# A change to a kernel

A Trainium2 kernel in raw Bass. Each change is traced through the code before it is run; then its result is given, and at the end why.

## The inputs

From the reference program:

~~~python
kernel_name = 'mk_adj_preln_d2_adj_512_a20f2c'
_drawn_inputs = setup_inputs
def setup_inputs(seed: int = 0):
    np.random.seed(seed)
    _w = jnp.asarray
    def _rec_inputs():
        import jax
        import jax.numpy as jnp
        _gk = jax.random.key(seed)
        x = -0.0002928 + 1 * jax.random.normal(jax.random.fold_in(_gk, 1), (4096, 512), jnp.float32)
        _a = jax.random.bernoulli(jax.random.fold_in(_gk, 2), 0.00390625, (4096, 4096))
        _a = jnp.logical_or(_a, jnp.swapaxes(_a, -1, -2))
        _a = jnp.logical_or(_a, jnp.eye(4096, dtype=bool))
        _af = _a.astype(jnp.float32)
        _af = _af * jax.random.uniform(jax.random.fold_in(_gk, 3), (4096, 4096), jnp.float32, 0.05, 1)
        adj = _af
        return x, adj
    x, adj = _rec_inputs()
    def _L0_gnn_setup():
        import jax, jax.numpy as jnp
        import numpy as np
        N = 8192
        D = 512
        key = jax.random.key(seed)
        k_h, k_a, k_q, k_k, k_v = jax.random.split(key, 5)
        H = jax.random.normal(k_h, (N, D), dtype=jnp.float32)
        A = jax.random.uniform(k_a, (N, N), dtype=jnp.float32)
        W_Q = jax.random.uniform(k_q, (D, D), dtype=jnp.float32)
        W_K = jax.random.uniform(k_k, (D, D), dtype=jnp.float32)
        W_V = jax.random.uniform(k_v, (D, D), dtype=jnp.float32)
        return {'H': H, 'A': A, 'W_Q': W_Q, 'W_K': W_K, 'W_V': W_V}
    _L0_gnn_all = _L0_gnn_setup()
    _L0_gnn_in = {k: v for k, v in _L0_gnn_all.items() if k in ('W_Q', 'W_K', 'W_V', )}
    del _L0_gnn_all
    def _L1_gnn_setup():
        import jax, jax.numpy as jnp
        import numpy as np
        N, DIN, F, H = (4096, 512, 64, 8)
        EPS = float(np.finfo(np.float64).eps)
        key = jax.random.key(seed)
        ks = jax.random.split(key, 6)
        scale_k = (6.0 / (DIN + F)) ** 0.5
        scale_a = (6.0 / (F + 1)) ** 0.5
        return {'x': jax.random.normal(ks[0], (N, DIN), jnp.float32), 'adj': jax.random.normal(ks[1], (N, N), jnp.float32), 'kernels': jax.random.uniform(ks[2], (H, DIN, F), jnp.float32, -scale_k, scale_k), 'attn_self': jax.random.uniform(ks[3], (H, F), jnp.float32, -scale_a, scale_a), 'attn_neigh': jax.random.uniform(ks[4], (H, F), jnp.float32, -scale_a, scale_a), 'biases': jnp.zeros((H, F), jnp.float32)}
    _L1_gnn_all = _L1_gnn_setup()
    _L1_gnn_in = {k: v for k, v in _L1_gnn_all.items() if k in ('kernels', 'attn_self', 'attn_neigh', 'biases', )}
    del _L1_gnn_all
    return {
        "x": x,
        "adj": adj,
        "L0_gnn_W_Q": _L0_gnn_in["W_Q"],
        "L0_gnn_W_K": _L0_gnn_in["W_K"],
        "L0_gnn_W_V": _L0_gnn_in["W_V"],
        "L1_gnn_kernels": _L1_gnn_in["kernels"],
        "L1_gnn_attn_self": _L1_gnn_in["attn_self"],
        "L1_gnn_attn_neigh": _L1_gnn_in["attn_neigh"],
        "L1_gnn_biases": _L1_gnn_in["biases"],
    }
def setup_inputs(seed=0):
    import zlib
    import numpy as np
    out = dict(_drawn_inputs(seed))
    spreads = {'L1_gnn_biases': (0.0, 0.8)}
    factors = {'L0_gnn_W_Q': 8.0,
     'L0_gnn_W_K': 7.871,
     'L1_gnn_kernels': 8.0,
     'L1_gnn_attn_self': 8.0,
     'L1_gnn_attn_neigh': 8.0}
    for name, (base, spread) in spreads.items():
        noise = np.random.default_rng([zlib.crc32(name.encode()), seed]).standard_normal(out[name].shape)
        drawn = base * np.exp(spread * noise) if base else spread * noise
        out[name] = jnp.asarray(drawn.astype(out[name].dtype))
    for name, factor in factors.items():
        out[name] = (out[name] * factor).astype(out[name].dtype)
    return out
~~~

## The kernel

This version passes the check below. Parts that the changes do not touch are left out, as marked.

~~~python
from contextlib import ExitStack
import numpy as np
import concourse.bass as bass
from concourse import mybir
ALU = mybir.AluOpType
ACT = mybir.ActivationFunctionType
AX = mybir.AxisListType
F32 = mybir.dt.float32
F16 = mybir.dt.float16
P = 128
N, D = 4096, 512
HEADS, F = 8, 64
BLOCKS = N // P
DT = D // P
CHUNK = 512
CHUNKS = N // CHUNK
TPC = CHUNK // P
LN_EPS = 1e-5
SUM_EPS = float(np.finfo(np.float64).eps)
P_SCALE = 2.0 ** 15
G_TOP = 1024.0
G_LEAST = 1e-30
# ... lines 23 to 29 stand in the diff
        self.number = 2 * pair + offset
        self.parity = offset % 2
        self.pair = pair + offset // 2
def ge(eng, sem, value):
    if isinstance(value, int) and value <= 0:
        return
    eng.wait_ge(sem, value)
def hold(eng, held):
    eng.sem_inc(held, 1)
def pipeline(eng, step, lag):
    def static(j):
        step(lambda k: RowBlock(j // 2, j % 2 - k) if 0 <= j - k < BLOCKS else None)
    for j in range(4):
        static(j)
    with eng.Fori(2, BLOCKS // 2) as pair:
        for offset in range(2):
            step(lambda k: RowBlock(pair, offset - k))
    for j in range(BLOCKS, BLOCKS + lag):
        static(j)
def open_allocator(nc, stack, prefix):
    def sb(name, shape, dt=F32):
        return stack.enter_context(nc.sbuf_tensor(prefix + name, shape, dt))
    def ps(name, shape=(P, CHUNK)):
        return stack.enter_context(nc.psum_tensor(prefix + name, list(shape), F32))
    def sem(name):
        return stack.enter_context(nc.semaphore(prefix + name))
# ... lines 56 to 67 left out
        sb, ps, sem = open_allocator(nc, stack, "m_")
# ... lines 69 to 92 left out
def project_rows(nc, kind, ident, rows, weights, res):
    query = kind == QUERY
    with ExitStack() as stack:
        sb, ps, sem = open_allocator(nc, stack, kind[0] + "_")
        xin = sb("xin", [P, 2, D])
        stats = sb("stats", [P, 6])
        mv = sb("mv", [P, 2])
        var = sb("var", [P, 1])
        std = sb("std", [P, 1])
        r0 = sb("r0", [P, 1])
        vrr = sb("vrr", [P, 1])
        corr = sb("corr", [P, 1])
        rstd = sb("rstd", [P, 2])
# ... lines 106 to 112 stand in the diff
        var_ready, std_ready = sem("var_ready"), sem("std_ready")
        norm_ready, h_ready = sem("norm_ready"), sem("h_ready")
        hT_ready, hT_copied, y_ready = sem("hT_ready"), sem("hT_copied"), sem("y_ready")
        stored = [sem("stored0"), sem("stored1")]
        if query:
            gtop = sb("gtop", [P, 1])
            gunit = sb("gunit", [P, 1])
            ginv = sb("ginv", [P, 1])
            gs = sb("gs", [P, D])
            gT = sb("gT", [P, 2, 2, D], F16)
            psG = ps("psG")
            g_step = sem("g_step")
            gs_ready, gT_ready = sem("gs_ready"), sem("gT_ready")
            gT_high, gT_low = sem("gT_high"), sem("gT_low")
            hT_high, hT_low = sem("hT_high"), sem("hT_low")
            h_high, h_low = sem("h_high"), sem("h_low")
        else:
            asn = sb("asn", [P, 2, D])
            fx = sb("fx", [P, 2, GROUPS, FX])
# ... lines 132 to 138 stand in the diff
        block = stack.enter_context(nc.Block())
        x_rows = rows.rearrange("(b p) d -> b p d", p=P)
        @block.sync
        def _(sp):
            if not query:
                sp.dma_start(weights, res["w_dram"].rearrange("(t p) n -> p t n", p=P)).then_inc(w_loaded, 16)
                for i, name in enumerate(("attn_self", "attn_neigh")):
                    sp.dma_start(asn[:, i, :], res[name].partition_broadcast(P)).then_inc(w_loaded, 16)
            def step(at):
                b = at(0)
                ge(sp, h_ready, b.number - 1)
                sp.dma_start(xin[:, b.parity, :], x_rows[b.number]).then_inc(x_loaded[b.parity], 16)
            pipeline(sp, step, 0)
# ... lines 152 to 161 stand in the diff
                        ge(act, h_low, b.number - 1)
# ... lines 163 to 240 stand in the diff
                pool.wait_ge(s, 16 * BLOCKS // 2)
            if not query:
                pool.wait_ge(sT_copied, 2)
                pool.dma_start(res["s_dram"].rearrange("(i q) m -> q i m", i=2), sT[:, :, :]).then_inc(s_stored, 16)
                pool.wait_ge(s_stored, 16)
# ... lines 246 to 324 stand in the diff
        wv = sb("wv", [P, DT, D])
        adj = sb("adj", [P, N])
        scores = sb("scores", [P, N])
        pT_hi = sb("pT_hi", [P, N], F16)
        pT_lo = sb("pT_lo", [P, N], F16)
        gT = sb("gT", [P, 2, 2, D], F16)
        row_scale = sb("row_scale", [P, 2])
        maxes = sb("maxes", [P, CHUNKS])
        neg_max = sb("neg_max", [P, 2])
        sums = sb("sums", [P, 2])
        recip = sb("recip", [P, 1])
# ... lines 336 to 340 left out
        psT = [ps("psT0"), ps("psT1")]
        psU, psV, psY = ps("psU"), ps("psV"), ps("psY")
        wv_loaded, x_loaded, x1_stored = sem("wv_loaded"), sem("x_loaded"), sem("x1_stored")
        adj_loaded = [sem(f"adj_loaded{q}") for q in range(CHUNKS // 2)]
# ... lines 345 to 349 left out
        u_ready, recip_ready, mean_ready = sem("u_ready"), sem("recip_ready"), sem("mean_ready")
        meanT_ready, meanT_copied = sem("meanT_ready"), sem("meanT_copied")
        y_ready, x1_ready = sem("y_ready"), sem("x1_ready")
        held, held_store = sem("held"), sem("held_store")
# ... lines 354 to 360 left out
            def step(at):
                b = at(0)
                ge(sp, scores_ready, CHUNKS * (b.number - 1))
                sp.dma_start(gT[:, b.parity, :, :], res["g_dram"][b.number]).then_inc(g_loaded[b.parity], 16)
                for q in range(CHUNKS // 2):
                    ge(sp, scores_taken, CHUNKS * (b.number - 1) + 2 * q + 2)
                    cols = slice(2 * q * CHUNK, (2 * q + 2) * CHUNK)
                    sp.dma_start(adj[:, cols], adj_rows[b.number, :, cols]).then_inc(adj_loaded[q], 16)
# ... lines 369 to 371 left out
            def step(at):
                a = at(2)
                if a:
                    ge(pool, x1_ready, a.number)
                    pool.wait_ge(mean_ready, a.number + 1)
                    hold(pool, held_store)
                    pool.dma_start(x_in[:, :], x_rows[a.number]).then_inc(x_loaded, 16)
                    pool.wait_ge(x1_ready, a.number + 1)
                    hold(pool, held_store)
                    pool.dma_start(x1_rows[a.number], x1_out[:, :]).then_inc(x1_stored, 16)
# ... lines 382 to 439 left out
            def step(at):
                b, a, z = at(0), at(1), at(2)
                for c in range(CHUNKS):
                    if a:
                        act.wait_ge(pT_ready, CHUNKS * a.number + c + 1)
                        act.activation(pT_hi[:, c * CHUNK:(c + 1) * CHUNK], psT[c % 2][:, :], ACT.Copy,
                                       scale=P_SCALE).then_inc(pT_high, 1)
                    if z and c == 1:
                        act.wait_ge(meanT_ready, z.number + 1)
                        act.activation(mean_hT[:, :], psV[:, :], ACT.Copy).then_inc(meanT_copied, 1)
                if b:
                    act.wait_ge(neg_ready, b.number + 1)
                    act.activation(scores[:, :], scores[:, :], ACT.Exp, bias=neg_max[:, b.parity:b.parity + 1],
                                   accum_out=sums[:, b.parity:b.parity + 1]).then_inc(exp_ready, 1)
            pipeline(act, step, 2)
        @block.vector
        def _(dve):
            def step(at):
# ... lines 458 to 460 left out
                    dve.tensor_copy(row_scale[:, b.parity:b.parity + 1], res["row_scale"][:, bass.ds(b.number, 1)]
                                    ).then_inc(scale_ready, 1)
                    dve.wait_ge(scale_ready, b.number + 1)
                for c in range(CHUNKS):
# ... lines 465 to 480 left out
                    if z and c == 3:
# ... lines 482 to 484 left out
                        dve.tensor_tensor(x1_out[:, :], psY[:, :], x_in[:, :], ALU.add).then_inc(x1_ready, 1)
                if b:
                    dve.wait_ge(scores_taken, CHUNKS * (b.number + 1))
                    dve.tensor_reduce(neg_max[:, b.parity:b.parity + 1], maxes[:, :], AX.X, ALU.max,
                                      negate=True).then_inc(neg_ready, 1)
                if a:
                    dve.wait_ge(exp_ready, a.number + 1)
                    dve.reciprocal(recip[:, :], sums[:, a.parity:a.parity + 1]).then_inc(recip_ready, 1)
                    dve.wait_ge(recip_ready, a.number + 1)
                    dve.wait_ge(u_ready, a.number + 1)
                    ge(dve, meanT_ready, a.number)
                    dve.tensor_scalar(mean_h[:, :], psU[:, :], recip[:, :], 1.0 / P_SCALE, ALU.mult, ALU.mult
# ... lines 497 to 503 stand in the diff
    ACT_HEADS = 2
    VEC_HEADS = GH - ACT_HEADS
    LEAD = 2
# ... lines 507 to 528 stand in the diff
        squared, pool_squared, exped, masked = sem("squared"), sem("pool_squared"), sem("exped"), sem("masked")
        w_used = sem("w_used")
        outT_copied, nat_ready, nat_taken = sem("outT_copied"), sem("nat_ready"), sem("nat_taken")
        eps_added, recip_ready, biased, y_ready = sem("eps_added"), sem("recip_ready"), sem("biased"), sem("y_ready")
        y_stored = sem("y_stored")
        block = stack.enter_context(nc.Block())
        adjT_view = res["adjT"].rearrange("(b p) (c m) -> b c p m", p=P, m=MC)
        s_view = res["s_dram"].rearrange("(g h b) m -> g h (b m)", g=GROUPS, h=GH)
        x1_view = res["x1_dram"].rearrange("(c t p) (g d) -> c g p t d", t=MT, p=P, g=GROUPS)
        y_view = res["out"].rearrange("(c t p) (g d) -> c g p t d", t=MT, p=P, g=GROUPS)
# ... lines 539 to 602 stand in the diff
                                   bias=fx[:, slot, GH * F + a:GH * F + a + 1]).then_inc(squared, 1)
# ... lines 604 to 708 stand in the diff
                            pe.matmul(psO[pair][half][F * i:F * i + F, :], fx[:, slot, F * a:F * a + F],
                                      w[:, slot, a, half * CHUNK:(half + 1) * CHUNK],
                                      start=False, stop=False, skip_group_check=True)
                for half in range(HALVES):
                    for a in range(GH):
                        mm = pe.matmul(psR[half][32 * a:32 * a + 32, :], ones[:, :],
# ... lines 715 to 732 stand in the diff
    fx_dram = nc.dram_tensor("fx_dram", [BLOCKS, P, GROUPS, FX], F32).ap()
    s_dram = nc.dram_tensor("s_dram", [HEADS * BLOCKS, P], F32).ap()
    with nc.sbuf_tensor("ident", [P, P], F32) as ident:
        make_identity(nc, ident)
        with ExitStack() as stack:
            def resident(name, shape, dt):
                return stack.enter_context(nc.sbuf_tensor(name, shape, dt))
            res = {"x": x, "adj": adj, "w_v": wv, "g_dram": g_dram, "x1_dram": x1_dram,
# ... lines 741 to 744 left out
            with nc.sbuf_tensor("m_sb", [P, DT, D], F32) as m_sb, nc.semaphore("row_scale_ready") as ready:
# ... lines 746 to 749 left out
        with nc.sbuf_tensor("wk1_sb", [P, DT, D], F32) as wk1_sb:
# ... lines 751 to 774 left out
~~~

## The check

Each version is built for the chip and then run in the instruction-level simulator with its race detector on. The run must end, and the outputs must be finite and agree with the reference within bounds. A version can fail by a data race, a semaphore race, a deadlock, NaN or inf, wrong values, a read of memory that it has not written, or a refusal by the build. The simulator fills memory that was never written with NaN and refuses most reads of bytes that still belong to an earlier tile.

## Change 1, to the kernel above

~~~diff
--- before.py
+++ after.py
@@ -23,7 +23,7 @@
 GROUPS = 2
 GH = HEADS // GROUPS
 MC = 1024
-FX = GH * F + 2 * GH
+FX = GH * F + GH
 QUERY, GRAPH = "query", "graph"
 class RowBlock:
     def __init__(self, pair, offset):
@@ -106,7 +106,8 @@
         shift = sb("shift", [P, 2])
         h = sb("h", [P, 2, D])
         hT = sb("hT", [P, 2, D])
-        psT, psY = ps("psT"), ps("psY")
+        psT = [ps("psT0"), ps("psT1")]
+        psY = [ps("psY0"), ps("psY1")]
         x_loaded = [sem("x_loaded0"), sem("x_loaded1")]
         w_loaded = sem("w_loaded")
         dve_stat = sem("dve_stat")
@@ -132,7 +133,7 @@
             s_all = sb("s_all", [P, HEADS, BLOCKS])
             sT = sb("sT", [P, 2, P])
             prod = sb("prod", [P, 2, D])
-            feats_copied, prod_ready, sn_ready = sem("feats_copied"), sem("prod_ready"), sem("sn_ready")
+            feats_copied, prod_ready, s_ready = sem("feats_copied"), sem("prod_ready"), sem("s_ready")
             record_ready = sem("record_ready")
             sT_ready, sT_copied, s_stored = sem("sT_ready"), sem("sT_copied"), sem("s_stored")
         held, held_store = sem("held"), sem("held_store")
@@ -152,10 +153,23 @@
         @block.scalar
         def _(act):
             def step(at):
-                b, a = at(0), at(1)
+                b, a, z = at(0), at(1), at(2)
                 if b:
                     act.wait_ge(var_ready, b.number + 1)
                     act.activation(std[:, :], var[:, :], ACT.Sqrt).then_inc(std_ready, 1)
+                if a:
+                    act.wait_ge(hT_ready, a.number + 1)
+                    ge(act, y_ready, a.number - 1)
+                    if query:
+                        ge(act, hT_low, a.number - 1)
+                    act.activation(hT[:, a.parity, :], psT[a.parity][:, :], ACT.Copy).then_inc(hT_copied, 1)
+                if z and not query:
+                    act.wait_ge(y_ready, z.number + 1)
+                    ge(act, stored[z.parity], 16 * z.pair)
+                    act.activation(fx[:, z.parity, :, 0:GH * F],
+                                   psY[z.parity][:, :].rearrange("p (g f) -> p g f", g=GROUPS),
+                                   ACT.Copy).then_inc(feats_copied, 1)
+                if b:
                     act.wait_ge(norm_ready, b.number + 1)
                     ge(act, hT_ready, b.number - 1)
                     if query:
@@ -163,78 +177,69 @@
                     act.activation(h[:, b.parity, :], xin[:, b.parity, :], ACT.Relu,
                                    bias=shift[:, b.parity:b.parity + 1],
                                    scale=rstd[:, b.parity:b.parity + 1]).then_inc(h_ready, 1)
-                    act.wait_ge(hT_ready, b.number + 1)
-                    ge(act, y_ready, b.number - 1)
-                    if query:
-                        ge(act, hT_low, b.number - 1)
-                    act.activation(hT[:, b.parity, :], psT[:, :], ACT.Copy).then_inc(hT_copied, 1)
-                if a and query:
-                    act.wait_ge(gT_ready, a.number + 1)
-                    ge(act, stored[a.parity], 16 * a.pair)
-                    act.activation(gT[:, a.parity, 0, :], psG[:, :], ACT.Copy).then_inc(gT_high, 1)
-                if a and not query:
-                    act.wait_ge(y_ready, a.number + 1)
-                    ge(act, stored[a.parity], 16 * a.pair)
-                    act.activation(fx[:, a.parity, :, 0:GH * F], psY[:, :].rearrange("p (g f) -> p g f", g=GROUPS),
-                                   ACT.Copy).then_inc(feats_copied, 1)
-            pipeline(act, step, 1)
+                if z and query:
+                    act.wait_ge(gT_ready, z.number + 1)
+                    ge(act, stored[z.parity], 16 * z.pair)
+                    act.activation(gT[:, z.parity, 0, :], psG[:, :], ACT.Copy).then_inc(gT_high, 1)
+            pipeline(act, step, 2)
             if not query:
+                act.wait_ge(sT_ready, 2)
                 for half in range(2):
-                    act.wait_ge(sT_ready, 2)
-                    act.activation(sT[:, half, :], psT[:, half * P:(half + 1) * P], ACT.Copy).then_inc(sT_copied, 1)
+                    act.activation(sT[:, half, :], psT[0][:, half * P:(half + 1) * P], ACT.Copy).then_inc(sT_copied, 1)
         @block.tensor
         def _(pe):
             ge(pe, w_loaded, 0 if query else 48)
             def step(at):
-                b, a = at(0), at(1)
-                if b:
-                    pe.wait_ge(h_ready, b.number + 1)
-                    ge(pe, hT_copied, b.number)
+                a, z = at(1), at(2)
+                if a:
+                    pe.wait_ge(h_ready, a.number + 1)
+                    ge(pe, hT_copied, a.number - 1)
                     for t in range(DT):
-                        mm = pe.transpose(psT[:, t * P:(t + 1) * P], h[:, b.parity, t * P:(t + 1) * P], ident[:, :])
+                        mm = pe.transpose(psT[a.parity][:, t * P:(t + 1) * P], h[:, a.parity, t * P:(t + 1) * P],
+                                          ident[:, :])
                     mm.then_inc(hT_ready, 1)
-                if a and query:
-                    pe.wait_ge(gs_ready, a.number + 1)
-                    ge(pe, gT_low, a.number)
+                if z and query:
+                    pe.wait_ge(gs_ready, z.number + 1)
+                    ge(pe, gT_low, z.number)
                     for t in range(DT):
                         mm = pe.transpose(psG[:, t * P:(t + 1) * P], gs[:, t * P:(t + 1) * P], ident[:, :])
                     mm.then_inc(gT_ready, 1)
-                if b:
-                    pe.wait_ge(hT_copied, b.number + 1)
-                    ge(pe, gs_ready if query else feats_copied, b.number)
+                if a:
+                    pe.wait_ge(hT_copied, a.number + 1)
+                    ge(pe, gs_ready if query else feats_copied, a.number - 1)
                     for t in range(DT):
-                        mm = pe.matmul(psY[:, :], hT[:, b.parity, t * P:(t + 1) * P], weights[:, t, :],
+                        mm = pe.matmul(psY[a.parity][:, :], hT[:, a.parity, t * P:(t + 1) * P], weights[:, t, :],
                                        start=(t == 0), stop=(t == DT - 1))
                     mm.then_inc(y_ready, 1)
-            pipeline(pe, step, 1)
+            pipeline(pe, step, 2)
             if not query:
-                pe.wait_ge(sn_ready, 2 * BLOCKS)
+                pe.wait_ge(s_ready, BLOCKS)
                 pe.wait_ge(hT_copied, BLOCKS)
                 s_cols = s_all[:, :, :].rearrange("p h b -> p (h b)")
                 for half in range(2):
-                    pe.transpose(psT[:, half * P:(half + 1) * P], s_cols[:, half * P:(half + 1) * P],
+                    pe.transpose(psT[0][:, half * P:(half + 1) * P], s_cols[:, half * P:(half + 1) * P],
                                  ident[:, :]).then_inc(sT_ready, 1)
         @block.gpsimd
         def _(pool):
             def step(at):
-                b, a = at(0), at(1)
-                if b and query:
-                    pool.wait_ge(h_ready, b.number + 1)
-                    pool.tensor_copy(res["h_hi"][:, b.number, :], h[:, b.parity, :]).then_inc(h_high, 1)
-                    pool.wait_ge(h_high, b.number + 1)
-                    pool.tensor_tensor(res["h_lo"][:, b.number, :], h[:, b.parity, :],
-                                       res["h_hi"][:, b.number, :], ALU.subtract).then_inc(h_low, 1)
+                a, z = at(1), at(2)
                 if a and query:
-                    pool.wait_ge(gT_low, a.number + 1)
-                    pool.wait_ge(gT_high, a.number + 1)
+                    pool.wait_ge(h_ready, a.number + 1)
+                    pool.tensor_copy(res["h_hi"][:, a.number, :], h[:, a.parity, :]).then_inc(h_high, 1)
+                    pool.wait_ge(h_high, a.number + 1)
+                    pool.tensor_tensor(res["h_lo"][:, a.number, :], h[:, a.parity, :],
+                                       res["h_hi"][:, a.number, :], ALU.subtract).then_inc(h_low, 1)
+                if z and query:
+                    pool.wait_ge(gT_low, z.number + 1)
+                    pool.wait_ge(gT_high, z.number + 1)
                     hold(pool, held_store)
-                    pool.dma_start(res["g_dram"][a.number], gT[:, a.parity, :, :]).then_inc(stored[a.parity], 16)
-                if a and not query:
-                    pool.wait_ge(feats_copied, a.number + 1)
-                    pool.wait_ge(record_ready, a.number + 1)
+                    pool.dma_start(res["g_dram"][z.number], gT[:, z.parity, :, :]).then_inc(stored[z.parity], 16)
+                if z and not query:
+                    pool.wait_ge(feats_copied, z.number + 1)
+                    pool.wait_ge(record_ready, z.number + 1)
                     hold(pool, held_store)
-                    pool.dma_start(res["fx_dram"][a.number], fx[:, a.parity, :, :]).then_inc(stored[a.parity], 16)
-            pipeline(pool, step, 1)
+                    pool.dma_start(res["fx_dram"][z.number], fx[:, z.parity, :, :]).then_inc(stored[z.parity], 16)
+            pipeline(pool, step, 2)
             if query:
                 pool.wait_ge(h_low, BLOCKS)
             for s in stored:
@@ -246,79 +251,91 @@
         @block.vector
         def _(dve):
             SMALL = 6
-            def step(at):
-                b, a = at(0), at(1)
+            def variance(b):
+                n = b.number
+                dve.wait_ge(x_loaded[b.parity], 16 * (b.pair + 1))
+                dve.bn_stats(stats[:, :], xin[:, b.parity, :]).then_inc(dve_stat, 1)
+                dve.wait_ge(dve_stat, SMALL * n + 1)
+                hold(dve, held)
+                dve.bn_aggr(mv[:, :], stats[:, :]).then_inc(dve_stat, 1)
+                dve.wait_ge(dve_stat, SMALL * n + 2)
+                dve.tensor_scalar(var[:, :], mv[:, 1:2], LN_EPS, None, ALU.add).then_inc(var_ready, 1)
+            def norm(b):
+                n = b.number
+                dve.wait_ge(std_ready, n + 1)
+                dve.reciprocal(r0[:, :], std[:, :]).then_inc(dve_stat, 1)
+                dve.wait_ge(dve_stat, SMALL * n + 3)
+                dve.scalar_tensor_tensor(out=vrr[:, :], in0=r0[:, :], scalar=var[:, :], in1=r0[:, :],
+                                         op0=ALU.mult, op1=ALU.mult).then_inc(dve_stat, 1)
+                dve.wait_ge(dve_stat, SMALL * n + 4)
+                dve.tensor_scalar(corr[:, :], vrr[:, :], -0.5, 1.5, ALU.mult, ALU.add).then_inc(dve_stat, 1)
+                dve.wait_ge(dve_stat, SMALL * n + 5)
+                dve.tensor_tensor(rstd[:, b.parity:b.parity + 1], r0[:, :], corr[:, :], ALU.mult).then_inc(dve_stat, 1)
+                dve.wait_ge(dve_stat, SMALL * n + 6)
+                dve.scalar_tensor_tensor(out=shift[:, b.parity:b.parity + 1], in0=mv[:, 0:1], scalar=-1.0,
+                                         in1=rstd[:, b.parity:b.parity + 1],
+                                         op0=ALU.mult, op1=ALU.mult).then_inc(norm_ready, 1)
+            def scale_g(z):
+                n = z.number
+                dve.wait_ge(y_ready, n + 1)
+                ge(dve, gs_ready, n)
+                dve.tensor_reduce(gtop[:, :], psY[z.parity][:, :], AX.X, ALU.max,
+                                  apply_absolute_value=True).then_inc(g_step, 1)
+                dve.wait_ge(g_step, 3 * n + 1)
+                dve.tensor_scalar(gunit[:, :], gtop[:, :], G_LEAST, 1.0 / G_TOP, ALU.max, ALU.mult).then_inc(g_step, 1)
+                dve.wait_ge(g_step, 3 * n + 2)
+                dve.tensor_scalar(res["row_scale"][:, bass.ds(n, 1)], gunit[:, :], float(D) ** -0.5, None, ALU.mult)\
+                   .then_inc(res["row_scale_ready"], 1)
+                dve.reciprocal(ginv[:, :], gunit[:, :]).then_inc(g_step, 1)
+                dve.wait_ge(g_step, 3 * n + 3)
+                ge(dve, gT_ready, n)
+                dve.tensor_scalar(gs[:, :], psY[z.parity][:, :], ginv[:, :], None, ALU.mult).then_inc(gs_ready, 1)
+            def split_hT(a):
+                n = a.number
+                dve.wait_ge(hT_copied, n + 1)
+                src = hT[:, a.parity, :].rearrange("p (t q) -> p t q", t=DT)
+                dve.tensor_copy(res["hT_hi"][:, :, n, :], src).then_inc(hT_high, 1)
+                dve.wait_ge(hT_high, n + 1)
+                dve.tensor_tensor(res["hT_lo"][:, :, n, :], src, res["hT_hi"][:, :, n, :],
+                                  ALU.subtract).then_inc(hT_low, 1)
+            def split_g(z):
+                dve.wait_ge(gT_high, z.number + 1)
+                dve.tensor_tensor(gT[:, z.parity, 1, :], psG[:, :], gT[:, z.parity, 0, :],
+                                  ALU.subtract).then_inc(gT_low, 1)
+            def attention_terms(z):
+                n = z.number
+                if isinstance(n, int) and n == 0:
+                    dve.wait_ge(w_loaded, 48)
+                dve.wait_ge(feats_copied, n + 1)
+                ge(dve, s_ready, n)
+                ge(dve, record_ready, n)
+                for i in range(2):
+                    dve.tensor_tensor(prod[:, i, :].rearrange("p (g f) -> p g f", g=GROUPS),
+                                      fx[:, z.parity, :, 0:GH * F],
+                                      asn[:, i, :].rearrange("p (g f) -> p g f", g=GROUPS),
+                                      ALU.mult).then_inc(prod_ready, 1)
+                dve.wait_ge(prod_ready, 2 * n + 1)
+                dve.tensor_reduce(s_all[:, :, n], prod[:, 0, :].rearrange("p (h f) -> p h f", h=HEADS),
+                                  AX.X, ALU.add).then_inc(s_ready, 1)
+                dve.wait_ge(prod_ready, 2 * n + 2)
+                dve.tensor_reduce(fx[:, z.parity, :, GH * F:FX],
+                                  prod[:, 1, :].rearrange("p (g h f) -> p g h f", g=GROUPS, h=GH),
+                                  AX.X, ALU.add, negate=True).then_inc(record_ready, 1)
+            def step(at):
+                b, a, z = at(0), at(1), at(2)
                 if b:
-                    n = b.number
-                    dve.wait_ge(x_loaded[b.parity], 16 * (b.pair + 1))
-                    dve.bn_stats(stats[:, :], xin[:, b.parity, :]).then_inc(dve_stat, 1)
-                    dve.wait_ge(dve_stat, SMALL * n + 1)
-                    hold(dve, held)
-                    dve.bn_aggr(mv[:, :], stats[:, :]).then_inc(dve_stat, 1)
-                    dve.wait_ge(dve_stat, SMALL * n + 2)
-                    dve.tensor_scalar(var[:, :], mv[:, 1:2], LN_EPS, None, ALU.add).then_inc(var_ready, 1)
-                    dve.wait_ge(std_ready, n + 1)
-                    dve.reciprocal(r0[:, :], std[:, :]).then_inc(dve_stat, 1)
-                    dve.wait_ge(dve_stat, SMALL * n + 3)
-                    dve.scalar_tensor_tensor(out=vrr[:, :], in0=r0[:, :], scalar=var[:, :], in1=r0[:, :],
-                                             op0=ALU.mult, op1=ALU.mult).then_inc(dve_stat, 1)
-                    dve.wait_ge(dve_stat, SMALL * n + 4)
-                    dve.tensor_scalar(corr[:, :], vrr[:, :], -0.5, 1.5, ALU.mult, ALU.add).then_inc(dve_stat, 1)
-                    dve.wait_ge(dve_stat, SMALL * n + 5)
-                    dve.tensor_tensor(rstd[:, b.parity:b.parity + 1], r0[:, :], corr[:, :], ALU.mult).then_inc(dve_stat, 1)
-                    dve.wait_ge(dve_stat, SMALL * n + 6)
-                    dve.scalar_tensor_tensor(out=shift[:, b.parity:b.parity + 1], in0=mv[:, 0:1], scalar=-1.0,
-                                             in1=rstd[:, b.parity:b.parity + 1],
-                                             op0=ALU.mult, op1=ALU.mult).then_inc(norm_ready, 1)
+                    variance(b)
+                if z and query:
+                    scale_g(z)
+                if b:
+                    norm(b)
+                if z and not query:
+                    attention_terms(z)
                 if a and query:
-                    n = a.number
-                    dve.wait_ge(y_ready, n + 1)
-                    ge(dve, gs_ready, n)
-                    dve.tensor_reduce(gtop[:, :], psY[:, :], AX.X, ALU.max,
-                                      apply_absolute_value=True).then_inc(g_step, 1)
-                    dve.wait_ge(g_step, 3 * n + 1)
-                    dve.tensor_scalar(gunit[:, :], gtop[:, :], G_LEAST, 1.0 / G_TOP, ALU.max, ALU.mult).then_inc(g_step, 1)
-                    dve.wait_ge(g_step, 3 * n + 2)
-                    dve.tensor_scalar(res["row_scale"][:, bass.ds(n, 1)], gunit[:, :], float(D) ** -0.5, None, ALU.mult)\
-                       .then_inc(res["row_scale_ready"], 1)
-                    dve.reciprocal(ginv[:, :], gunit[:, :]).then_inc(g_step, 1)
-                    dve.wait_ge(g_step, 3 * n + 3)
-                    ge(dve, gT_ready, n)
-                    dve.tensor_scalar(gs[:, :], psY[:, :], ginv[:, :], None, ALU.mult).then_inc(gs_ready, 1)
-                if b and query:
-                    n = b.number
-                    dve.wait_ge(hT_copied, n + 1)
-                    src = hT[:, b.parity, :].rearrange("p (t q) -> p t q", t=DT)
-                    dve.tensor_copy(res["hT_hi"][:, :, n, :], src).then_inc(hT_high, 1)
-                    dve.wait_ge(hT_high, n + 1)
-                    dve.tensor_tensor(res["hT_lo"][:, :, n, :], src, res["hT_hi"][:, :, n, :],
-                                      ALU.subtract).then_inc(hT_low, 1)
-                if a and query:
-                    n = a.number
-                    dve.wait_ge(gT_high, n + 1)
-                    dve.tensor_tensor(gT[:, a.parity, 1, :], psG[:, :], gT[:, a.parity, 0, :],
-                                      ALU.subtract).then_inc(gT_low, 1)
-                if a and not query:
-                    n = a.number
-                    if isinstance(n, int) and n == 0:
-                        dve.wait_ge(w_loaded, 48)
-                    dve.wait_ge(feats_copied, n + 1)
-                    feats = fx[:, a.parity, :, 0:GH * F]
-                    for i in range(2):
-                        dve.tensor_tensor(prod[:, i, :].rearrange("p (g f) -> p g f", g=GROUPS), feats,
-                                          asn[:, i, :].rearrange("p (g f) -> p g f", g=GROUPS),
-                                          ALU.mult).then_inc(prod_ready, 1)
-                    dve.wait_ge(prod_ready, 2 * n + 1)
-                    dve.tensor_reduce(s_all[:, :, n], prod[:, 0, :].rearrange("p (h f) -> p h f", h=HEADS),
-                                      AX.X, ALU.add).then_inc(sn_ready, 1)
-                    dve.wait_ge(prod_ready, 2 * n + 2)
-                    dve.tensor_reduce(fx[:, a.parity, :, GH * F + GH:FX],
-                                      prod[:, 1, :].rearrange("p (g h f) -> p g h f", g=GROUPS, h=GH),
-                                      AX.X, ALU.add).then_inc(sn_ready, 1)
-                    dve.wait_ge(sn_ready, 2 * n + 2)
-                    dve.tensor_scalar(fx[:, a.parity, :, GH * F:GH * F + GH],
-                                      fx[:, a.parity, :, GH * F + GH:FX], -1.0, None, ALU.mult).then_inc(record_ready, 1)
-            pipeline(dve, step, 1)
+                    split_hT(a)
+                if z and query:
+                    split_g(z)
+            pipeline(dve, step, 2)
 def attend(nc, ident, res):
     with ExitStack() as stack:
         sb, ps, sem = open_allocator(nc, stack, "a_")
@@ -497,7 +514,8 @@
                                       ).then_inc(mean_ready, 1)
             pipeline(dve, step, 2)
 def aggregate(nc, ident, res):
-    KS = 4
+    KS = 8
+    AS = 4
     MT = MC // P
     HALVES = MC // CHUNK
     PAIRS = GH // 2
@@ -507,22 +525,22 @@
     FAR = 1e19
     with ExitStack() as stack:
         sb, ps, sem = open_allocator(nc, stack, "w_")
-        adjT = sb("adjT", [P, KS, MC])
-        far = sb("far", [P, MC])
+        far = sb("far", [P, AS, MC])
         fx = sb("fx", [P, KS, FX])
         s_rows = sb("s_rows", [P, 2, GH, MC])
         w = sb("w", [P, KS, GH, MC])
-        zeros = sb("zeros", [P, CHUNK], F16)
+        zeros = sb("zeros", [P, P], F16)
         ones = sb("ones", [P, 32])
         bias = sb("bias", [P, HEADS * F])
         outT = sb("outT", [P, PAIRS + 1, MC])
-        x1 = sb("x1", [P, MT, GH * F])
         y = sb("y", [P, MT, GH * F])
+        x1 = outT[:, 0:PAIRS, :].rearrange("p a m -> p (a m)").rearrange("p (t d) -> p t d", t=MT)
         recip = sb("recip", [P, MT, GH])
         psO = [[ps(f"psO{p}{half}") for half in range(HALVES)] for p in range(PAIRS)]
         psR = [ps(f"psR{half}") for half in range(HALVES)]
         psN = [ps("psN0"), ps("psN1")]
-        k_loaded = [sem(f"k_loaded{i}") for i in range(KS)]
+        adj_loaded = [sem(f"adj_loaded{i}") for i in range(AS)]
+        fx_loaded = [sem(f"fx_loaded{i}") for i in range(KS)]
         s_loaded, bias_loaded, x1_loaded = sem("s_loaded"), sem("bias_loaded"), sem("x1_loaded")
         const_ready = sem("const_ready")
         far_ready, diff_ready = sem("far_ready"), sem("diff_ready")
@@ -539,64 +557,56 @@
         BANKS = (PAIRS + 1) * HALVES
         PARTS = GROUPS * (N // MC)
         TURNS = BLOCKS // KS
-        def sweep(eng, step, first=None, middle=None, late=None):
-            def turn_of(o, c, group, turn):
+        LOAD_AT, ADD_AT = 3, 6
+        def nothing(*_):
+            pass
+        def sweep(eng, step, tile=nothing, first=nothing, late=nothing, last=nothing):
+            def turn_of(o, c, group, turn, behind=nothing):
                 for slot in range(KS):
                     u = TURNS * o + turn
                     step(o, c, group, KS * turn + slot, slot, u, KS * u + slot)
+                    behind(slot)
             def part(c, group):
                 o = GROUPS * c + group
-                if first:
-                    first(o, c, group)
-                with eng.Fori(0, TURNS // 2) as turn:
+                first(o, c, group)
+                with eng.Fori(0, TURNS - 2) as turn:
                     turn_of(o, c, group, turn)
-                if middle:
-                    middle(o, c, group)
-                with eng.Fori(TURNS // 2, TURNS - 1) as turn:
-                    turn_of(o, c, group, turn)
-                if late:
-                    late(o, c, group)
-                turn_of(o, c, group, TURNS - 1)
-            for group in range(GROUPS):
-                part(0, group)
-            with eng.Fori(1, N // MC) as c:
-                for group in range(GROUPS):
-                    part(c, group)
-        def exists(q):
-            return not isinstance(q, int) or q >= 0
+                before = not isinstance(o, int) or o > 0
+                turn_of(o, c, group, TURNS - 2, lambda t: tile(o - 1, t) if before else None)
+                turn_of(o, c, group, TURNS - 1,
+                        lambda slot: late(o - 1, c - 1 + group, 1 - group, slot) if before else None)
+                if before:
+                    last(o - 1, c - 1 + group, 1 - group)
+            part(0, 0)
+            with eng.Fori(0, N // MC - 1) as c:
+                part(c, 1)
+                part(c + 1, 0)
+            part(N // MC - 1, 1)
         @block.sync
         def _(sp):
             sp.dma_start(bias[:, :], res["biases"].partition_broadcast(P)).then_inc(bias_loaded, 16)
-            def store_y(q, c, group):
-                sp.wait_ge(y_ready, q + 1)
-                sp.dma_start(y_view[c, group], y[:, :, :]).then_inc(y_stored, 16)
-            def load_x1(q, c, group):
-                ge(sp, y_ready, q)
+            def load_x1(q, c, group, slot=LOAD_AT):
+                if slot != LOAD_AT:
+                    return
+                sp.wait_ge(nat_ready, MT * (q + 1))
                 sp.dma_start(x1[:, :, :], x1_view[c, group]).then_inc(x1_loaded, 16)
             def first(o, c, group):
-                if exists(o - 2):
+                if not (isinstance(o, int) and o < 2):
                     sp.wait_ge(w_used, KS + BLOCKS * (o - 1))
                 sp.dma_start(s_rows[:, group, :, :],
                              s_view[group, :, bass.ds(c * MC, MC)].partition_broadcast(P)).then_inc(s_loaded, 16)
             def step(o, c, group, k, slot, u, g):
+                sp.wait_ge(masked, g + 1)
+                sp.dma_start(far[:, slot % AS, :], adjT_view[k, c]).then_inc(adj_loaded[slot % AS], 16)
                 sp.wait_ge(w_used, g + 1)
-                sp.dma_start(adjT[:, slot, :], adjT_view[k, c]).then_inc(k_loaded[slot], 16)
-                sp.dma_start(fx[:, slot, :], res["fx_dram"][k, :, group, :]).then_inc(k_loaded[slot], 16)
-            def middle(o, c, group):
-                if exists(o - 2):
-                    store_y(o - 2, c - 1, group)
-                if exists(o - 1):
-                    load_x1(o - 1, c - 1 + group, 1 - group)
-            sweep(sp, step, first, middle)
-            store_y(PARTS - 2, N // MC - 1, 0)
+                sp.dma_start(fx[:, slot, :], res["fx_dram"][k, :, group, :]).then_inc(fx_loaded[slot], 16)
+            sweep(sp, step, first=first, late=load_x1)
             load_x1(PARTS - 1, N // MC - 1, 1)
-            store_y(PARTS - 1, N // MC - 1, 1)
-            sp.wait_ge(y_stored, 16 * PARTS)
         @block.scalar
         def _(act):
             def step(o, c, group, k, slot, u, g):
                 act.wait_ge(s_loaded, 16 * (o + 1))
-                act.wait_ge(k_loaded[slot], 32 * (u + 1))
+                act.wait_ge(fx_loaded[slot], 16 * (u + 1))
                 act.wait_ge(w_used, g + 1)
                 for a in range(ACT_HEADS):
                     act.activation(w[:, slot, a, :], s_rows[:, group, a, :], ACT.Square,
@@ -604,105 +614,112 @@
                 act.wait_ge(squared, ACT_HEADS * (g + 1))
                 act.wait_ge(pool_squared, g + 1)
                 act.activation(w[:, slot, :, :], w[:, slot, :, :], ACT.Exp, scale=-1.0).then_inc(exped, 1)
-            sweep(act, step)
+            def store_y(q, c, group):
+                act.wait_ge(y_ready, q + 2)
+                act.dma_start(y_view[c, group], y[:, :, :]).then_inc(y_stored, 16)
+            sweep(act, step, last=store_y)
+            store_y(PARTS - 1, N // MC - 1, 1)
+            act.wait_ge(y_stored, 16 * (PARTS + 1))
         @block.gpsimd
         def _(pool):
+            pool.sem_inc(w_used, KS)
+            pool.sem_inc(masked, AS)
+            pool.sem_inc(nat_taken, 2)
+            pool.sem_inc(y_stored, 16)
+            pool.sem_inc(y_ready, 1)
             pool.memset(zeros[:, :], 0.0).then_inc(const_ready, 1)
             pool.memset(ones[:, :], 1.0).then_inc(const_ready, 1)
-            pool.wait_ge(bias_loaded, 16)
             def step(o, c, group, k, slot, u, g):
                 pool.wait_ge(diff_ready, VEC_HEADS * (g + 1))
                 half = w[:, slot, ACT_HEADS:GH, :]
                 pool.tensor_tensor(half, half, half, ALU.mult).then_inc(pool_squared, 1)
-            def add_bias(q, group):
-                pool.wait_ge(nat_taken, MT * (q + 1))
-                columns = bias[:, group * GH * F:(group + 1) * GH * F]
-                pool.tensor_tensor(y[:, :, :], y[:, :, :], columns.unsqueeze(1).broadcast_to([P, MT, GH * F]),
-                                   ALU.add).then_inc(biased, 1)
-            def late(o, c, group):
-                if exists(o - 1):
-                    add_bias(o - 1, 1 - group)
-            sweep(pool, step, late=late)
-            add_bias(PARTS - 1, 1)
+            sweep(pool, step)
         @block.vector
         def _(dve):
             def differ(o, group, slot, u, g):
                 dve.wait_ge(s_loaded, 16 * (o + 1))
-                dve.wait_ge(k_loaded[slot], 32 * (u + 1))
-                ge(dve, diff_ready, VEC_HEADS * g)
-                dve.tensor_scalar(far[:, :], adjT[:, slot, :], 0.0, FAR, ALU.is_le, ALU.mult).then_inc(far_ready, 1)
+                dve.wait_ge(adj_loaded[slot % AS], 16 * (KS // AS * u + slot // AS + 1))
+                here = far[:, slot % AS, :]
+                dve.tensor_scalar(here, here, 0.0, FAR, ALU.is_le, ALU.mult).then_inc(far_ready, 1)
+                dve.wait_ge(fx_loaded[slot], 16 * (u + 1))
                 dve.wait_ge(w_used, g + 1)
                 dve.wait_ge(far_ready, g + 1)
                 for a in range(ACT_HEADS, GH):
                     dve.scalar_tensor_tensor(out=w[:, slot, a, :], in0=s_rows[:, group, a, :],
-                                             scalar=fx[:, slot, GH * F + a:GH * F + a + 1], in1=far[:, :],
+                                             scalar=fx[:, slot, GH * F + a:GH * F + a + 1], in1=here,
                                              op0=ALU.add, op1=ALU.add).then_inc(diff_ready, 1)
             def mask(slot, g):
                 dve.wait_ge(exped, g + 1)
                 dve.scalar_tensor_tensor(out=w[:, slot, 0:ACT_HEADS, :],
-                                         in0=adjT[:, slot, :].unsqueeze(1).broadcast_to([P, ACT_HEADS, MC]), scalar=0.0,
-                                         in1=w[:, slot, 0:ACT_HEADS, :], op0=ALU.is_gt, op1=ALU.mult).then_inc(masked, 1)
+                                         in0=far[:, slot % AS, :].unsqueeze(1).broadcast_to([P, ACT_HEADS, MC]),
+                                         scalar=0.0, in1=w[:, slot, 0:ACT_HEADS, :],
+                                         op0=ALU.is_equal, op1=ALU.mult).then_inc(masked, 1)
             def step(o, c, group, k, slot, u, g):
+                ahead = (slot + LEAD) % KS, u + (slot + LEAD) // KS, g + LEAD
                 if not (isinstance(k, int) and k + LEAD >= BLOCKS):
-                    ahead = slot + LEAD
-                    differ(o, group, ahead % KS, u + ahead // KS, g + LEAD)
+                    differ(o, group, *ahead)
+                elif not (isinstance(o, int) and o == PARTS - 1):
+                    differ(o + 1, 1 - group, *ahead)
                 mask(slot, g)
             def copy_out(q):
                 dve.wait_ge(w_used, KS + BLOCKS * (q + 1))
-                ge(dve, nat_ready, MT * q)
+                dve.wait_ge(y_ready, q + 1)
                 for i, banks in enumerate(psO + [psR]):
                     for half in range(HALVES):
                         dve.tensor_copy(outT[:, i, half * CHUNK:(half + 1) * CHUNK], banks[half][:, :]
                                         ).then_inc(outT_copied, 1)
-            def normalise(q):
-                ge(dve, y_stored, 16 * q)
-                for t in range(MT):
-                    nat = psN[t % 2]
-                    n = MT * q + t
-                    dve.wait_ge(nat_ready, n + 1)
-                    sums = nat[:, PAIRS * P:(PAIRS + 1) * P].rearrange("p (a r) -> p a r", a=GH)[:, :, 0]
-                    dve.tensor_scalar(recip[:, t, :], sums, SUM_EPS, None, ALU.add).then_inc(eps_added, 1)
-                    dve.wait_ge(eps_added, n + 1)
-                    dve.reciprocal(recip[:, t, :], recip[:, t, :]).then_inc(recip_ready, 1)
-                    dve.wait_ge(recip_ready, n + 1)
-                    dve.tensor_tensor(y[:, t, :].rearrange("p (a f) -> p a f", a=GH),
-                                      nat[:, 0:PAIRS * P].rearrange("p (a f) -> p a f", a=GH),
-                                      recip[:, t, :].unsqueeze(2).broadcast_to([P, GH, F]), ALU.mult
-                                      ).then_inc(nat_taken, 1)
-            def add_x1(q):
+            def normalise(q, t):
+                if t == 0:
+                    dve.wait_ge(y_stored, 16 * (q + 1))
+                nat = psN[t % 2]
+                n = MT * q + t
+                dve.wait_ge(nat_ready, n + 1)
+                sums = nat[:, PAIRS * P:(PAIRS + 1) * P].rearrange("p (a r) -> p a r", a=GH)[:, :, 0]
+                dve.tensor_scalar(recip[:, t, :], sums, SUM_EPS, None, ALU.add).then_inc(eps_added, 1)
+                dve.wait_ge(eps_added, n + 1)
+                dve.reciprocal(recip[:, t, :], recip[:, t, :]).then_inc(recip_ready, 1)
+                dve.wait_ge(recip_ready, n + 1)
+                dve.tensor_tensor(y[:, t, :].rearrange("p (a f) -> p a f", a=GH),
+                                  nat[:, 0:PAIRS * P].rearrange("p (a f) -> p a f", a=GH),
+                                  recip[:, t, :].unsqueeze(2).broadcast_to([P, GH, F]), ALU.mult
+                                  ).then_inc(nat_taken, 1)
+            def add_x1(q, c, group, slot=ADD_AT):
+                if slot != ADD_AT:
+                    return
+                dve.wait_ge(nat_taken, 2 + MT * (q + 1))
+                columns = bias[:, group * GH * F:(group + 1) * GH * F]
+                dve.tensor_tensor(y[:, :, :], y[:, :, :], columns.unsqueeze(1).broadcast_to([P, MT, GH * F]),
+                                  ALU.add).then_inc(biased, 1)
                 dve.wait_ge(biased, q + 1)
                 dve.wait_ge(x1_loaded, 16 * (q + 1))
                 dve.scalar_tensor_tensor(out=y[:, :, :], in0=y[:, :, :], scalar=0.0, in1=x1[:, :, :],
                                          op0=ALU.max, op1=ALU.add).then_inc(y_ready, 1)
             def first(o, c, group):
-                for slot in range(LEAD):
-                    differ(o, group, slot, TURNS * o, BLOCKS * o + slot)
-                if exists(o - 1):
+                if isinstance(o, int) and o == 0:
+                    for slot in range(LEAD):
+                        differ(o, group, slot, 0, slot)
+                else:
                     copy_out(o - 1)
-                if exists(o - 2):
-                    add_x1(o - 2)
-            def middle(o, c, group):
-                if exists(o - 1):
-                    normalise(o - 1)
-            sweep(dve, step, first, middle)
+            dve.wait_ge(bias_loaded, 16)
+            sweep(dve, step, tile=normalise, first=first, late=add_x1)
             copy_out(PARTS - 1)
-            add_x1(PARTS - 2)
-            normalise(PARTS - 1)
-            add_x1(PARTS - 1)
+            for t in range(MT):
+                normalise(PARTS - 1, t)
+            add_x1(PARTS - 1, N // MC - 1, 1)
         @block.tensor
         def _(pe):
-            pe.sem_inc(w_used, KS)
             pe.wait_ge(const_ready, 2)
             def first(o, c, group):
                 ge(pe, outT_copied, BANKS * o)
                 for bank in psO[0] + psO[1] + psR:
-                    pe.matmul(bank[:, :], zeros[:, 0:P], zeros[:, :], start=True, stop=False, skip_group_check=True)
+                    pe.matmul(bank[:, :].rearrange("p (i q) -> p i q", q=P), zeros[:, :],
+                              zeros[:, :].unsqueeze(1).broadcast_to([P, CHUNK // P, P]), start=True, stop=False, skip_group_check=True)
             def step(o, c, group, k, slot, u, g):
                 for pair in reversed(range(PAIRS)):
                     if pair:
                         pe.wait_ge(exped, g + 1)
                     else:
-                        pe.wait_ge(masked, g + 1)
+                        pe.wait_ge(masked, AS + g + 1)
                     for half in range(HALVES):
                         for i in range(2):
                             a = 2 * pair + i
@@ -715,18 +732,16 @@
                                        w[:, slot, a, half * CHUNK:(half + 1) * CHUNK],
                                        start=False, stop=False, skip_group_check=True)
                 mm.then_inc(w_used, 1)
-            def turn_back(q):
-                pe.wait_ge(outT_copied, BANKS * (q + 1))
-                for t in range(MT):
-                    ge(pe, nat_taken, MT * q + t - 1)
-                    for i in range(PAIRS + 1):
-                        mm = pe.transpose(psN[t % 2][:, i * P:(i + 1) * P], outT[:, i, t * P:(t + 1) * P], ident[:, :])
-                    mm.then_inc(nat_ready, 1)
-            def middle(o, c, group):
-                if exists(o - 1):
-                    turn_back(o - 1)
-            sweep(pe, step, first, middle)
-            turn_back(PARTS - 1)
+            def turn_back(q, t):
+                if t == 0:
+                    pe.wait_ge(outT_copied, BANKS * (q + 1))
+                pe.wait_ge(nat_taken, MT * q + t + 1)
+                for i in range(PAIRS + 1):
+                    mm = pe.transpose(psN[t % 2][:, i * P:(i + 1) * P], outT[:, i, t * P:(t + 1) * P], ident[:, :])
+                mm.then_inc(nat_ready, 1)
+            sweep(pe, step, tile=turn_back, first=first)
+            for t in range(MT):
+                turn_back(PARTS - 1, t)
 def program(nc, x, adj, adjT, wqT, wkT, wv, wk1, attn_self, attn_neigh, biases, out):
     g_dram = nc.dram_tensor("g_dram", [BLOCKS, P, 2, D], F16).ap()
     x1_dram = nc.dram_tensor("x1_dram", [N, D], F32).ap()
~~~

### Trace

1. The hunks in order.
- `FX` falls from 264 to 260 floats.
- `project_rows`: `psT`, `psY` become two banks each; `sn_ready` becomes `s_ready`; scalar, tensor, gpsimd and vector bodies become a three-stage pipeline with lag 2; only the negated neighbour term is kept in `fx`.
- `aggregate`: `KS` 8, `AS` 4; `adjT` is removed and `far` becomes a ring of 4; `x1` aliases `outT[:, 0:2]`; `zeros` shrinks to [P,128]; `k_loaded` splits into `adj_loaded` and `fx_loaded`; `sweep` is reshaped; initial credits move to gpsimd `sem_inc`; `store_y` moves to the scalar queue; the bias add moves to vector.

2. PSUM count. Project, query: psT 2 + psY 2 + psG 1 = 5 banks. Aggregate: psO 4, psR 2, psN 2 = 8, unchanged.

3. SBUF of `aggregate`, per partition: far 4·4096 = 16384; fx 8·260·4 = 8320; s_rows 2·4·4096 = 32768; w 8·4·4096 = 131072; zeros 256; ones 128; bias 2048; outT 3·4096 = 12288; y 8·256·4 = 8192; recip 128; ident 512. The sum is 212096. The limit is about 212,800, so about 700 bytes remain. The residents of the earlier phases sit in an inner `with` and `wk1_sb` in another; whether `aggregate` runs outside both is in omitted lines. Before the change: adjT 16384, far 4096, fx 4224, s_rows 32768, w 65536, zeros 1024, ones 128, bias 2048, outT 12288, x1 8192, y 8192, recip 128. The tight fit with tiny `zeros` suggests the sum is meant; 212096 is below about 212,800.

4. Project, vector order for trip b, z=b-2, a=b-1: variance(b), scale_g(z), norm(b), split_hT(a), split_g(z). Scalar: sqrt(b), hT copy(a), h(b), gT high(z). PE: psT transposes(a), psG(z), psY(a). Pool: h split(a), store(z). Could these deadlock? sqrt(b) needs var(b). hT(a) needs PE transposes(a), which need h(a) from the previous trip and hT_copied ≥ a-1. scale_g(z) needs y(z), last trip. PE psG(z) needs gs(z) and gT_low ≥ z, that is split_g(z-1), last trip. psY(a) needs hT_copied(a) and gs_ready ≥ a-1 = z+1, so scale_g(z), which psG(z) already waited for. Scalar h(b) waits norm(b), which follows scale_g(z) and needs only std(b). split_hT(a) needs hT copy(a). Scalar hT copy(a) waits hT_low ≥ a-1: split_hT(a-2), done. The query cycle closes.

5. Overwrites in project. `var` is written by variance(b) and read by norm(b-1), which precedes on the same queue; its completion is seen because stat 6 of n-1 is waited after corr. Does var(b)'s write run over the scalar sqrt(b-1) read? norm(b-1) waited std_ready. Does `mv` written by bn_aggr(b) race shift(b-1), whose only increment is norm_ready? These are the same engine in order, as in the passing text, where the next trip's bn_aggr likewise followed; now scale_g does not sit between them, and bn_aggr(b) waits `dve_stat` ≥ SMALL·n + 1, the increment of bn_stats(b), which was issued after shift(b-1) and so covers its read. `std` is written by sqrt(b) and read by reciprocal(b-1): var_ready(b) was incremented after norm(b-1) waited on stat 3, so closed. `shift[b.parity]` is read by h(b-2), and norm(b) follows std_ready(b), whose scalar sqrt(b) was issued after h(b-2). Is h(b-2) complete? PE transposes(b-2) and hT copy(b-2) precede in trip b-1 on scalar and waited hT_ready(b-2), thus h_ready. Closed. `rstd` is the same.

6. h[b.parity] written by h(b): earlier readers are transposes(b-2), `hT_ready ≥ b-1`, and pool's h_low ≥ b-1. xin reload for b waits h_ready ≥ b-1, meaning h(b-2) is done; bn_stats(b-2) preceded it. psT[a.parity] rewritten by transpose(a) needs copy(a-2): hT_copied ≥ a-1. hT[a.parity] rewritten needs matmul(a-2): y_ready ≥ a-1. psY[a.parity] rewritten needs readers of a-2: query gs_ready ≥ a-1 (the last reader is gs, behind gtop in g_step); graph feats_copied ≥ a-1. Closed.

7. `gs(z)` is rewritten after gT_ready ≥ z. psG(z) overwrite: gT_low ≥ z, and split_g waited gT_high. gT[z.parity, 0]: stored ≥ 16·z.pair. `pair` at z=2 is 1, so one store on that parity. `gtop` is rewritten after gs_ready ≥ n; gunit's readers are row_scale and reciprocal, where g_step 3n+3 covers the latter and, since it was issued earlier on the same engine, the former.

8. Graph phase. Scalar fx copy(z) waits y_ready(z) and stored. Vector attention_terms(z) comes after norm(b); scalar order is sqrt(b), hT(a), fx(z), h(b). PE psY(a) needs feats_copied ≥ a-1 = z+1, thus fx(z), which scalar issues after hT copy(a), which needs transposes(a) and y_ready ≥ a-1. No cycle. prod is rewritten after s_ready ≥ n and record_ready ≥ n. The first conditional `isinstance(n,int) and n==0` fires in the static part. The `tensor_reduce` writes [P, 2, 4] into `fx[..., 256:260]` with a 4-D input [P,2,4,64]; input X is the last axis. The passing reduce had that form; negate=True appears in `attend` for max, here with add. Negation of the sum gives the same -s. Final: s_ready ≥ 32 and hT_copied ≥ 32 before psT[0] reuse. Scalar reads psT[0] halves after both; gpsimd waits sT_copied 2.

9. pipeline, lag 2: static j=0..3, Fori 2..16 with numbers 4..31, then j=32,33 static. RowBlock(j//2, j%2-k): offset -2 gives parity 0, pair-1. The lag-0 sync is unchanged.

10. Aggregate `sweep`: TURNS = 4. Fori covers turns 0,1, then 2 with `tile`, 3 with `late`, then `last`. Parts: (0,0); for c in 0..2: part(c,1), part(c+1,0); part(3,1). o = 2c+group: 0; 1,2;3,4;5,6;7. PARTS = 8. The late arguments: group=1 gives c-1+1 = c, 1-1 = 0, so o-1 is (c,0). group=0 gives (c-1,1). Correct.

11. Values of `far` after the change: is_le gives 1 where adj ≤ 0, times 1e19; edges give 0. Mask `is_equal 0` selects edges. The diff heads add far, squares reach 1e38, finite, and exp gives 0. Correct. Heads 0,1, the ACT heads: Square of s_row + fx bias with -neigh; s_rows plus (-s_neigh), as before. The index GH·F + a still names the negated value.

12. far ring. sync step g waits masked ≥ g+1 with AS = 4 credits: real masks ≥ g-3, so mask(g-4) completed; slot g%4. Other readers of far(g-4) are differ's stt instructions, issued before mask(g-4) on vector; mask waits exped, which waits pool_squared, which waits diff_ready. Complete. Loads per adj slot: index KS/AS·u + slot//AS + 1 = 2u+1 or 2u+2; right. Only one load per semaphore is in flight, because load g needs mask(g-4). fx: w_used ≥ g+1 with 8 credits means real ≥ g-7, block g-8 used by PE; other fx readers, Square and differ for g-8, are behind exped. Right.

13. Does far starve? differ(g+2) precedes mask(g) on vector; it needs adj load g+2, requiring mask(g-2). Done. Sync order though: adj(g), then a wait w_used ≥ g+1 (PE step g-8), then fx(g). adj(g) waits mask(g-4). Vector's differ(g+2) needs w_used ≥ g+3, PE step g-6. PE step g-6 needs mask(g-6). Fine in steady state.

14. Part boundary. Vector first(o): copy_out(o-1) waits w_used ≥ 8+32o, all steps of part o-1. Vector had already issued differ for the first two blocks of o and all masks of o-1. PE finishes o-1 given those masks: `masked ≥ AS+g+1`. Then PE first(o) waits outT_copied ≥ 6o. Differ(o+1) at the tail waits s_loaded ≥ 16(o+2). Sync first(o+1) waits w_used ≥ 8+32·o for o+1 ≥ 2 (8+BLOCKS·(o'-1), o'=o+1), i.e. parts through o-1. Sync reaches it after issuing all of part o's loads and load_x1 in slot 3 of turn 3. Late is at g=27 of the part, step first then behind; it waits nat_ready ≥ 8·o for q=o-1: turn 2's PE tiles at local steps 16..23. Vector normalise at 16..23 follows. Available without sync past local 27? PE step 23 needs far loads to 23, and they are issued. Closed. Vector at local 30 differ(o+1, local 0): needs s_rows, far local 32, whose load needs mask 28. Fine. s_rows[group] reuse for part o' needs part o'-2 done: closed. fx of g+2 next part waits w_used local 24. Fine.

15. Does late load_x1 overwrite outT safely? nat_ready ≥ 8(q+1) means all transposes of q finished reading outT. Earlier outT copies are then complete. Next copy_out(o) writes outT[:,0:2] over x1: waits y_ready ≥ q+1; with the 1 credit, real adds ≥ q, so add_x1(q-1) is done, the last reader of x1 for q-1. At copy_out(q) that is the prior part's data. Right. The x1 view merges `p a m` of contiguous outT slice: 2·1024 = 8·256. Right.

16. y life. normalise(q,0) waits y_stored ≥ 16(q+1): a 16 credit plus q stores, so store(q-1) landed. Scalar's store(q-1) is issued in `last`, at the end of part q, waiting y_ready ≥ q-1+2 = q+1, real q adds. Vector's add_x1(q-1) is at slot 6 of turn 3 in part q. Normalise(q) occurs in part q+1 turn 2. Scalar would reach it. Final: normalise(7) waits store(6), from scalar's last(6) in part 7; add_x1(6) at part 7. Good. Final waits 16·9. Final x1 load and store ordering match.

17. add_x1 waits nat_taken ≥ 2+8(q+1): right. PE turn_back waits nat_taken ≥ 8q+t+1 with 2 credits: real ≥ 8q+t-1, the tile two back. Right. PE/vector ordering at turn 2: PE step g+16+t then transpose t, needing normalise t-2, which vector issues after mask of t-2. No cycle. nat_ready for vector normalise(t): needs PE step t, which needs mask(t), issued earlier. Also exped for that step, done. But outT_copied suffices early.

18. A semaphore race question: gpsimd increments w_used, masked, nat_taken, y_stored and y_ready as credits, while other engines increment them. Each of the real increments lies downstream of gpsimd's credits: PE waits `const_ready` 2, incremented after them on the same queue, and masks need `pool_squared`. A wait such as `w_used ≥ 8` can be met by the credit alone. `y_stored` is credited 16 before its first DMA; the DMA rules of the Trainium skill ask that a DMA semaphore be 0 at first DMA use. In counts the credit is consistent, since every store is alone in flight and waits are multiples of 16; whether a check refuses it is not visible.

19. Operand legality. The zeroing matmul writes [P,4,128] = 512 columns from a step-0 moving pattern of 128 F16 zeros, one bank, every byte covered. `zeros` and `ones` are written before `const_ready` 2. Bias is waited once on vector, its only reader. `far` in place in `tensor_scalar` has identical input and output patterns.

20. Weighing. No count disagreed. The remaining doubts are the SBUF margin of about 700 bytes and the credited `y_stored`. The riskiest new access is the x1 load into `outT`; `sp.wait_ge(nat_ready, MT * (q + 1))` closes the read side, and `dve.wait_ge(y_ready, q + 1)` in `copy_out` closes the reuse. The forecast is a pass.

Verdict before the run: it passes the check (chance of passing: 80 in 100).

### Result

The version passed the check.

## Why change 1 passed

A near version deadlocked:

~~~text
DeadlockException: Deadlock detected!
simulate(): machine quiescent with 42 timeline(s) still parked — deadlock:
  core 0 I-10699: parked on SemWait { wait: SyncWait { sync_type: semaphore, id: 202, ant_name: Some("w_nat_ready"), wait_mode: sem_ge_reg, wait_value: None, wait_reg: Some("SP_tmp_4253") }, receive_overhead_ns: 0 }
  core 0 I-10773: parked on SemWait { wait: SyncWait { sync_type: semaphore, id: 182, ant_name: Some("w_fx_loaded0"), wait_mode: sem_ge_reg, wait_value: None, wait_reg: Some("Activation_tmp_5421") }, receive_overhead_ns: 4 }
[cut]
~~~

From that version to this one (the hunks that bear on the fault; 4 others are left out):

~~~diff
--- before.py
+++ after.py
@@ -558,4 +558,5 @@
         PARTS = GROUPS * (N // MC)
         TURNS = BLOCKS // KS
+        LOAD_AT, ADD_AT = 3, 6
         def nothing(*_):
             pass
@@ -573,7 +574,6 @@
                 before = not isinstance(o, int) or o > 0
                 turn_of(o, c, group, TURNS - 2, lambda t: tile(o - 1, t) if before else None)
-                if before:
-                    late(o - 1, c - 1 + group, 1 - group)
-                turn_of(o, c, group, TURNS - 1)
+                turn_of(o, c, group, TURNS - 1,
+                        lambda slot: late(o - 1, c - 1 + group, 1 - group, slot) if before else None)
                 if before:
                     last(o - 1, c - 1 + group, 1 - group)
@@ -586,5 +586,7 @@
         def _(sp):
             sp.dma_start(bias[:, :], res["biases"].partition_broadcast(P)).then_inc(bias_loaded, 16)
-            def load_x1(q, c, group):
+            def load_x1(q, c, group, slot=LOAD_AT):
+                if slot != LOAD_AT:
+                    return
                 sp.wait_ge(nat_ready, MT * (q + 1))
                 sp.dma_start(x1[:, :, :], x1_view[c, group]).then_inc(x1_loaded, 16)
~~~

The tightest point is the x1 load on the in-order `sync` stream. `load_x1` waits `nat_ready` ≥ MT * (q + 1), so it needs the eighth transpose, issued after PE step 23 of the part. That step waits for mask 23. With `LEAD = 2`, vector issues differ 24 and 25 before masks 22 and 23, so the loads for blocks 24 and 25 must not stand behind this wait.

The near version called `late` before turn 3, hence before load 24. The cycle: sync waits for the eighth transpose, PE needs masks 22 and 23, vector's differ 24 needs block 24's loads, and those are behind sync's wait. The message shows SP parked on `w_nat_ready` and Activation parked on `w_fx_loaded0`; block 24 uses slot 0. The vector and PE waits are not in the printed part, so their places are likely.

Here `if slot != LOAD_AT`, with `LOAD_AT` 3, puts the wait after the loads of block 27, and 27 covers 25. Load 27 itself needs only mask 23 (`far`) and PE step 19 (`fx`), so nothing closes a loop. The deciding rule comes from the code: a wait on an in-order stream must not precede a load that its own producer needs.

The trace in hindsight. The forecast was right, and step 14 asked about the real risk, but closed it too loosely. It is false in "PE step 23 needs far loads to 23": differ 25 precedes mask 23, so loads to 25 are needed; 27 still covers them. Step 4 is false in "gs_ready ≥ a-1 = z+1, so scale_g(z)": a is z+1, so the wait is for z, met by scale_g(z-1). Step 8 is false in "feats_copied ≥ a-1 = z+1, thus fx(z)": again z, met by fx(z-1). Step 3's 212096 bytes recounts; its scope rested on left-out lines, and the build accepted it. Step 18's credit on `y_stored` passed the checker, while the Trainium skill's DMA rules ask for 0 at first DMA use; on a chip it is not run.

To carry over. When a wait is inserted into a load stream of a kernel whose consumer looks ahead, find the producer of the awaited count and add the lookahead: every load up to that producer's block plus the lead must be issued before the wait.
